# A change to a kernel

A Trainium2 kernel in raw Bass. Each change is traced through the code before it is run; then its result is given, and at the end why.

## The inputs

From the reference program:

~~~python
kernel_name = 'mk_adaln_ffn_d2_seqx_r4_a1afc7'
~~~

The reference program's inputs, by name, type and shape:

~~~text
x: float32 [32, 64, 1024]
cond_128: float32 [32, 128]
fside_S_0: float32 [64]
L0_cond_weight: float32 [64, 16, 9]
L0_cond_c_weight: float32 [64, 128]
L0_ffn_weight: float32 [1024, 1024]
L0_ffn_bias: float32 [1024]
L0_ffn_lora_A: float32 [3, 16, 1024]
L0_ffn_lora_B: float32 [3, 1024, 16]
L0_ffn_lora_start_indices: int32 [4]
L1_cond_W0: float32 [128, 128]
L1_cond_b0: float32 [128]
L1_cond_W1: float32 [128, 128]
L1_cond_b1: float32 [128]
L1_cond_W2: float32 [128, 8]
L1_cond_b2: float32 [8]
L1_cond_weight: float32 [8, 64, 64, 1]
L1_cond_bias_k: float32 [8, 64]
L1_ffn_A: float32 [64, 16, 1024]
L1_ffn_B: float32 [64, 1024, 16]
L1_ffn_Wr: float32 [64, 1024]
~~~

## The kernel

This version passes the check below. Parts that the changes do not touch are left out, as marked.

~~~python
from contextlib import ExitStack
import concourse.bass as bass
from concourse import mybir
# ... lines 4 to 9 stand in the diff
P = 128
NB, C, L = 32, 64, 1024
GROUPS = 4
GB = NB // GROUPS
NT = GB * C // P
TOK = NT * P
CG, CI, TAPS = 4, 16, 9
PH = 8
Q = L // PH
NCH = L // P
HALF = 512
KR_E, RANK, TOPK = 64, 16, 16
LORA = 3 * 16
FIRST = (("ident", 128), ("cond", 32), ("c_weight", 64), ("fside", 1), ("frow", 64), ("b0", 1), ("b1", 1), ("w2", 8), ("b2", 8))
LATER = (("mix_b", 64), ("batch_row", 32), ("adapter", 1), ("one", 1), ("mix_w", 512))
LORA_LO = 64
LORA_M = LORA_LO + LORA
# ... lines 27 to 45 left out
def adaln_ffn_kernel(nc, conv_x, x, taps, pieces, first_consts, hidden_w, later_consts, lora_a, lora_b,
                     starts, wr, expand, spread, out):
    with ExitStack() as ctx:
        def sb(name, shape, dt=F32):
            return ctx.enter_context(nc.sbuf_tensor(name, shape, dt))
        def sem(name):
            return ctx.enter_context(nc.semaphore(name))
# ... lines 53 to 55 left out
        x1 = sb("x1", [P, NT, L])
# ... lines 57 to 62 left out
        partial = sb("partial", [P, 2, HALF])
        toep = sb("toep", [P, CG, 2, P])
        ones = sb("ones", [P, P])
        cond_bc = sb("cond_bc", [P, GB, C])
        mixb_bc = sb("mixb_bc", [P, GB, C])
        agg = sb("agg", [P, NT, C])
# ... lines 69 to 76 stand in the diff
        lora_s2 = sb("lora_s2", [P, TOK], F32R)
        lora_mask = sb("lora_mask", [P, NB])
        top = sb("top", [P, NT, 16])
        left = sb("left", [P, 2, NT, KR_E])
        expd = sb("expd", [P, NT, KR_E])
        gate = sb("gate", [P, NT, KR_E])
        stat = sb("stat", [P, 3, NT])
# ... lines 84 to 88 left out
        hid = sb("hid", [P, 2, NB])
        ctx_t = sb("ctx_t", [P, GB])
        biases = sb("biases", [NB, 2, C])
        att = sb("att", [NB, 3, KC])
        attstat = sb("attstat", [NB, 3])
        att_t = sb("att_t", [P, NB])
        att_pair = sb("att_pair", [P, NB // 2, KC])
        def columns(tile, names, name):
            at = 0
            for n, w in names:
                if n == name:
                    return tile[:, at:at + w]
                at += w
        ident, cond_t, cw_t, fs, frow, b0s, b1s, w2s, b2s = (columns(consts1, FIRST, n) for n, _ in FIRST)
# ... lines 103 to 108 stand in the diff
        w1s = gate[:, 2:4, :].rearrange("p t e -> p (t e)")
        hidden_stage = gate[:, :, :].rearrange("p t e -> p (t e)")
        att_diag = expd[:, :, :].rearrange("p t e -> p (t e)").rearrange("p (b k) -> p b k", k=KC)
        reached = left[:, 0, 0:2, :].rearrange("p t e -> p (t e)").rearrange("p (n b) -> p n b", b=NB)
        count = left[:, 0, 2, :].rearrange("p (n b) -> p n b", b=NB)
        lora_b_stage = x1[:, 1, :]
        diag = x1[0:C, 2, 0:GB * C].rearrange("p (b c) -> p b c", b=GB)
        banks = [ctx.enter_context(nc.psum_tensor(f"bank{i}", [P, HALF], F32)) for i in range(8)]
# ... lines 117 to 119 left out
        s_later = sem("s_later")
        s_starts = sem("s_starts")
        s_lora_a = sem("s_lora_a")
        s_lora_b = sem("s_lora_b")
        s_wr = sem("s_wr")
        s_ones = sem("s_ones")
# ... lines 126 to 129 left out
        s_p_att = sem("s_p_att")
# ... lines 131 to 136 left out
        s_const_hi = sem("s_const_hi")
# ... lines 138 to 140 left out
        s_adapter = sem("s_adapter")
        s_const_lo = sem("s_const_lo")
# ... lines 143 to 165 left out
        s_conv = sem("s_conv")
        s_lora_h = sem("s_lora_h")
# ... lines 168 to 173 stand in the diff
        s_mix = sem("s_mix")
        s_item = sem("s_item")
# ... lines 176 to 186 left out
        s_gate_hi = sem("s_gate_hi")
        s_gates_out = sem("s_gates_out")
# ... lines 189 to 194 stand in the diff
        def step_used(eng, g, n):
            if n < 14:
# ... lines 197 to 240 left out
        def _(sp):
            def load_raw(r, piece):
                sp.dma_start(raw[:, r % RAWS, :], pieces[piece]).then_inc(s_raw[r % RAWS], 16)
# ... lines 244 to 246 left out
            def load_x(g, th, h):
                cols = slice(h * HALF, (h + 1) * HALF)
# ... lines 249 to 254 left out
            def store(g, t, h, read):
                sp.wait_ge(s_o, g * 22 + read)
                cols = slice(h * HALF, (h + 1) * HALF)
# ... lines 258 to 265 left out
            def cond_bias(g):
                sp.wait_ge(s_item, g * ITEMS + CONV0 + GB)
# ... lines 268 to 270 left out
            def mix_bias(g):
                sp.wait_ge(s_item, g * ITEMS + MIX0 + NCH)
# ... lines 273 to 275 left out
            def first_raw(n):
                sp.dma_start(raw_first(n), pieces[n]).then_inc(s_raw[n % 3], 16)
            def load_weights(unit, i):
                piece = (0, 0, 16, 16)[unit] + (0, 4, 2, 6)[i] + unit % 2
                sp.dma_start(raw_weights(unit, i), pieces[piece]).then_inc(s_comb_in[i], 16)
            def keep_weights(unit, step):
                i = (0, 1, 3, 2)[step]
                at = (0, 0, 8, 8)[unit] + 2 * step + unit % 2
                sp.wait_ge(s_comb_lo, 4 * unit + step + 1)
                sp.dma_start(kept[at, 0], kept_hi(unit, i).bitcast(F32)).then_inc(s_comb[i], 16)
                sp.dma_start(kept[at, 1], kept_lo(unit, i).bitcast(F32)).then_inc(s_comb[i], 16)
# ... lines 287 to 294 left out
            sp.dma_start(hidden_stage, hidden_w).then_inc(s_hidden_w, 16)
# ... lines 296 to 299 left out
            sp.dma_start(starts_i[:, :], starts.to_broadcast([P, 4])).then_inc(s_starts, 16)
            first_raw(1)
            sp.dma_start(consts2[:, :], later_consts).then_inc(s_later, 16)
            sp.dma_start(lora_a_raw, lora_a).then_inc(s_lora_a, 16)
            first_raw(2)
            sp.dma_start(lora_b_stage, lora_b).then_inc(s_lora_b, 16)
            sp.dma_start(wr_raw, wr).then_inc(s_wr, 16)
            def first_group():
# ... lines 308 to 314 left out
                next_raw(4)
                sp.wait_ge(s_lo, CONV0 + GB)
# ... lines 317 to 323 stand in the diff
                    for th in range(2):
                        load_x(0, th, h)
                next_raw(6)
                next_raw(7)
                sp.wait_ge(s_out_ctx, 16)
# ... lines 329 to 333 left out
                for i in range(4):
                    sp.wait_ge(s_comb_in[i], 16)
# ... lines 336 to 351 left out
                for i in range(4):
                    sp.wait_ge(s_comb_in[i], 32)
# ... lines 354 to 379 left out
            def group(g, last):
# ... lines 381 to 421 left out
                if g == 1:
                    for i in range(4):
                        sp.wait_ge(s_comb[i], 32 * 4)
# ... lines 425 to 458 left out
            for i in range(4):
                sp.wait_ge(s_stored[i], 32 * GROUPS)
        @block.gpsimd
# ... lines 462 to 471 stand in the diff
                    nonlocal step
                    ins.then_inc(s_adapter, 1)
                    step += 1
                    if wait:
                        pool.wait_ge(s_adapter, step)
                pool.wait_ge(s_later, 16)
                pool.wait_ge(s_starts, 16)
                then(pool.tensor_copy(starts_f[:, :], starts_i[:, :]))
                for n in range(4):
                    then(pool.tensor_scalar(reached[:, n, :], brow, starts_f[:, n:n + 1], None, ALU.is_ge), n == 3)
                low, high, least = count[:, 0, :], count[:, 1, :], lora_mask[:, :]
                then(pool.tensor_scalar(low, reached[:, 0, :], -1.0, 2.0, ALU.mult, ALU.add))
                then(pool.tensor_tensor(low, low, reached[:, 1, :], ALU.mult))
                then(pool.tensor_tensor(low, low, reached[:, 0, :], ALU.add))
                then(pool.tensor_tensor(high, reached[:, 3, :], low, ALU.subtract), False)
                then(pool.tensor_scalar(least, reached[:, 2, :], 3.0, None, ALU.mult))
# ... lines 488 to 494 stand in the diff
                for k in range(KC):
                    weight = att_pair[:, at, k:k + 1].to_broadcast([P, NT, C])
                    matrix = mixw[:, k:k + 1, :].to_broadcast([P, NT, C])
                    if k == 0:
                        pool.tensor_tensor(agg[:, :, :], weight, matrix, ALU.mult).then_inc(s_agg, 1)
                    else:
                        pool.tensor_tensor(agg_part[:, :, :], weight, matrix, ALU.mult).then_inc(s_agg, 1)
                        pool.wait_ge(s_agg, step + 2 * k)
                        pool.tensor_tensor(agg[:, :, :], agg[:, :, :], agg_part[:, :, :], ALU.add).then_inc(s_agg, 1)
                        pool.wait_ge(s_agg, step + 2 * k + 1)
            def onto_diagonal():
                for b in range(2):
# ... lines 507 to 522 stand in the diff
        def _(act):
            load_taps(act, 0)
            load_taps(act, 2)
            act.dma_start(consts1[:, :], first_consts).then_inc(s_first, 16)
            def split_raw(g, n):
                r = RAW_AT[n]
                raw_landed(act, g, r)
                act.activation(piece_hi[:, n % SLOTS, :], raw[:, r % RAWS, :], ACT.Copy).then_inc(s_piece_hi, 1)
            def split_hi(g, item, to, of):
                act.wait_ge(s_item, g * ITEMS + item + 1)
                act.activation(to, of, ACT.Copy).then_inc(s_hi, 1)
            def conv_hi(g, b):
                split_hi(g, CONV0 + b, u_conv(u_hi, b), u_conv(work, b))
            def sums_hi(g, at):
                for i, done in ((S1, 1), (S2, 3), (S4, 4), (S3, 4)):
                    act.wait_ge(s_sum, g * 8 - 8 + at + done)
                    of = (quarter(1, 1), quarter(0, 0), quarter(1, 0), quarter(0, 1))[i]
                    act.activation(sum_part(v_hi, i), of, ACT.Copy).then_inc(s_sum_hi, 1)
            def first_product(g, stage, to):
# ... lines 542 to 544 left out
                    act.wait_ge(s_o, g * 22)
                for s in range(2):
                    won(act, g, stage, 0, s)
# ... lines 548 to 556 stand in the diff
            def gates_exp(g):
                act.wait_ge(s_topk, 7 * g + 3)
                for t in range(NT):
                    act.activation(expd[:, t, :], left[:, 1, t, :], ACT.Exp,
                                   bias=stat[:, 0, t:t + 1]).then_inc(s_exp, 1)
            def gates_out(g, bank):
                act.wait_ge(s_gate_t, g + 1)
                act.activation(gate_t, banks[bank][0:KR_E, :], ACT.Copy).then_inc(s_gate_hi, 1)
                act.wait_ge(s_gate_hi, g + 1)
                act.dma_start(gates, gate_t).then_inc(s_gates_out, 16)
            def spread_gates(c):
                rows = gates[c * 8:(c + 1) * 8, None, :].to_broadcast([8, RANK, TOK])
                act.dma_start(gate_x[:, c % GATES, :], rows).then_inc(s_gate_x[c % GATES], 16)
# ... lines 570 to 573 left out
            def combined_hi(unit, step):
                i = (0, 1, 3, 2)[step]
                act.wait_ge(s_comb_sum, 4 * unit + step + 1)
                act.activation(kept_hi(unit, i), raw_weights(unit, i), ACT.Copy).then_inc(s_comb_hi, 1)
            def first_group():
                def hidden(n):
# ... lines 580 to 582 left out
                    act.activation(hid[:, n, :], banks[0][:, 0:NB], ACT.Gelu, bias=(b0s, b1s)[n]).then_inc(s_hid, 1)
                def spread_first():
                    act.wait_ge(s_p_ctx_bc, 1)
                    act.activation(cond_bc[:, :, :].rearrange("p b c -> p (b c)"), banks[1][:, :],
                                   ACT.Copy).then_inc(s_ctx_bc, 1)
                def biases_out(n, ready, step, done):
                    act.wait_ge(ready, step)
                    act.dma_start(spread[n:n + 1, :].rearrange("a (b c) -> (a b) c", c=C), biases[:, n, :]).then_inc(done, 16)
                def mix_bias():
                    act.wait_ge(s_out_mixb, 16)
                    act.dma_start(mixb_bc[:, :, :].rearrange("p b c -> p (b c)"),
                                  spread[1:2, 0:GB * C].to_broadcast([P, GB * C])).then_inc(s_mixb_bc, 16)
                def logits_exp():
                    act.wait_ge(s_att, 1)
# ... lines 597 to 608 stand in the diff
                    if n >= SLOTS:
                        piece_used(act, n - SLOTS)
                    act.activation(piece_hi[:, n % SLOTS, :], raw_first(n), ACT.Copy).then_inc(s_piece_hi, 1)
                hidden(0)
                spread_first()
                for b in range(GB):
# ... lines 615 to 621 left out
                    if b == 4:
                        split_first(1)
# ... lines 624 to 630 stand in the diff
                split_first(4)
# ... lines 632 to 637 stand in the diff
                    combined_hi(0, step)
                split_first(7)
# ... lines 640 to 681 left out
            def group(g, last):
# ... lines 683 to 688 left out
                        act.wait_ge(s_conv, g * GB + 1)
                        split_raw(g, 3)
# ... lines 691 to 696 stand in the diff
                next_split(15)
                for i, c in enumerate(CHUNKS):
# ... lines 699 to 731 left out
            first_group()
            for g in range(1, GROUPS):
# ... lines 734 to 740 stand in the diff
                dve.tensor_tensor(piece_lo[:, n % SLOTS, :], raw[:, r % RAWS, :],
                                  piece_hi[:, n % SLOTS, :].bitcast(F32), ALU.subtract).then_inc(s_piece_lo, 1)
            def split_lo(g, item, to, of, hi):
                dve.wait_ge(s_hi, g * ITEMS + item + 1)
                dve.tensor_tensor(to, of, hi, ALU.subtract).then_inc(s_lo, 1)
            def conv_item(b, bank):
                bias = cond_bc[:, b:b + 1, :].rearrange("p a (g o) -> p (a g) o", g=CG)
                dve.tensor_tensor(u_conv(work, b),
                                  banks[bank][:, :].rearrange("p (g j o) -> p g j o", g=CG, j=PH),
                                  bias[:, :, None, :].to_broadcast([P, CG, PH, CI]), ALU.add).then_inc(s_item, 1)
            def conv_lo(g, b):
                split_lo(g, CONV0 + b, u_conv(u_lo, b), u_conv(work, b), u_conv(u_hi, b).bitcast(F32))
            def masked(g, bank):
                dve.wait_ge(s_lora_h, g + 1)
                mask = lora_mask[0:LORA_M, bass.ds(g * GB, GB)]
                dve.tensor_tensor(lora_h[0:LORA_M, :].rearrange("p (b c) -> p b c", b=GB),
# ... lines 757 to 766 stand in the diff
            def add_partial(bank, s, done):
                dve.tensor_tensor(partial[:, s, :], partial[:, s, :], banks[bank][:, :], ALU.add).then_inc(done, 1)
            def mix_item(g, i, c, bank):
                dve.wait_ge(s_mix, g * NCH + i + 1)
                dve.tensor_tensor(work[:, c, :], banks[bank][:, :], mixb_bc[:, :, :].rearrange("p b c -> p (b c)"),
                                  ALU.add).then_inc(s_item, 1)
            def mix_lo(g, i, c):
                split_lo(g, MIX0 + i, v_lo[:, c, :], work[:, c, :], v_hi[:, c, :].bitcast(F32))
            def choose(g, bank):
                dve.wait_ge(s_score_n, g + 1)
                scores = left[:, 1, :, :]
                dve.tensor_reduce(scores.rearrange("p t e -> p (t e)"),
                                  banks[bank][:, :].rearrange("p (t a e) -> p t e a", t=NT, a=2), AX_X,
                                  ALU.add).then_inc(s_topk, 1)
# ... lines 781 to 786 left out
                dve.tensor_scalar(stat[:, 0, :], top[:, :, 0:1].rearrange("p t a -> p (t a)"), -1.0, None,
                                  ALU.mult).then_inc(s_topk, 1)
# ... lines 789 to 805 left out
                for t in range(NT):
                    last = dve.scalar_tensor_tensor(out=expd[:, t, :], in0=left[:, 1, t, :], scalar=NEG,
                                                    in1=expd[:, t, :], op0=ALU.is_equal, op1=ALU.mult,
                                                    accum_out=stat[:, 1, t:t + 1])
                last.then_inc(s_topk, 1)
                dve.wait_ge(s_topk, 7 * g + 7)
                dve.reciprocal(stat[:, 2, :], stat[:, 1, :]).then_inc(s_recip, 1)
                dve.wait_ge(s_recip, g + 1)
                for t in range(NT):
                    dve.tensor_scalar(gate[:, t, :], expd[:, t, :], stat[:, 2, t:t + 1], 2.0, ALU.mult,
                                      ALU.mult).then_inc(s_gate, 1)
            def gated(g, c, bank):
                dve.wait_ge(s_h, g * NCH + c + 1)
                dve.wait_ge(s_gate_x[c % GATES], g * (16 * NCH // GATES) + 16 * (c // GATES + 1))
                dve.tensor_tensor(work[:, c, :], banks[bank][:, :], gate_x[:, c % GATES, :], ALU.mult).then_inc(s_item, 1)
            def gated_lo(g, c):
                split_lo(g, H0 + c, u_lo[:, c, :], work[:, c, :], u_hi[:, c, :].bitcast(F32))
            def combine(unit, part=None):
                b11, b12, b21, b22 = (raw_weights(unit, i) for i in range(4))
                if part != 1:
                    for i in range(4):
                        dve.wait_ge(s_comb_in[i], 16 * (unit + 1))
                    dve.tensor_tensor(b11, b12, b11, ALU.subtract).then_inc(s_comb_sum, 1)
                    dve.tensor_tensor(b12, b22, b12, ALU.subtract).then_inc(s_comb_sum, 1)
# ... lines 830 to 832 left out
                dve.tensor_tensor(b22, b22, b11, ALU.subtract).then_inc(s_comb_sum, 1)
                dve.wait_ge(s_comb_sum, 4 * unit + 3)
                dve.tensor_tensor(b21, b21, b22, ALU.subtract).then_inc(s_comb_sum, 1)
            def combined_lo(unit, step):
                i = (0, 1, 3, 2)[step]
                dve.wait_ge(s_comb_hi, 4 * unit + step + 1)
                dve.tensor_tensor(kept_lo(unit, i), raw_weights(unit, i), kept_hi(unit, i).bitcast(F32),
                                  ALU.subtract).then_inc(s_comb_lo, 1)
            def first_group():
                def context():
                    dve.wait_ge(s_first, 16)
                    dve.wait_ge(s_p_ctx, 1)
                    dve.tensor_scalar(ctx_t[0:C, :], banks[3][0:C, 0:GB], fs[0:C], None, ALU.add).then_inc(s_ctx, 1)
                    dve.wait_ge(s_ctx, 1)
                    dve.tensor_tensor(diag, ident[0:C, None, 0:C].to_broadcast([C, GB, C]),
                                      ctx_t[0:C, :, None].to_broadcast([C, GB, C]), ALU.mult).then_inc(s_ctx, 1)
# ... lines 849 to 854 stand in the diff
                def softmax():
                    dve.wait_ge(s_att_exp, 1)
                    dve.reciprocal(attstat[:, 2:3], attstat[:, 1:2]).then_inc(s_att, 1)
                    dve.wait_ge(s_att, 2)
                    dve.tensor_scalar(att[:, 1, :], att[:, 0, :], attstat[:, 2:3], None, ALU.mult).then_inc(s_att, 1)
                    dve.wait_ge(s_att, 3)
                    dve.tensor_tensor(att_diag[0:NB], ident[0:NB, 0:NB, None].to_broadcast([NB, NB, KC]),
                                      att[:, 1, None, :].to_broadcast([NB, NB, KC]), ALU.mult).then_inc(s_mixb, 1)
                def mix_weights():
                    dve.wait_ge(s_p_att, 1)
                    dve.tensor_copy(att_t[0:KC, :], banks[6][0:KC, 0:NB]).then_inc(s_mixb, 1)
                    dve.wait_ge(s_p_att, 2)
                    both = banks[5][:, 0:NB * KC].rearrange("p (t b k) -> p t b k", b=2, k=KC)
                    dve.tensor_copy(att_pair[0:C], both[0:C, :, 0, :])
                    dve.tensor_copy(att_pair[C:P], both[C:P, :, 1, :]).then_inc(s_att, 1)
                def mix_bias():
# ... lines 871 to 877 stand in the diff
                    dve.tensor_tensor(to, of, hi.bitcast(F32), ALU.subtract).then_inc(s_const_lo, 1)
                def split_first(n):
                    dve.wait_ge(s_piece_hi, n + 1)
                    dve.tensor_tensor(piece_lo[:, n % SLOTS, :], raw_first(n),
                                      piece_hi[:, n % SLOTS, :].bitcast(F32), ALU.subtract).then_inc(s_piece_lo, 1)
                for b in range(GB):
# ... lines 884 to 888 left out
                    conv_item(b, 4 + b % 4)
                    if b:
# ... lines 891 to 896 stand in the diff
                        softmax_max()
                    if b == 6:
# ... lines 899 to 904 left out
                mix_weights()
                const_lo(1)
# ... lines 907 to 913 stand in the diff
                lora_rest(0)
                combine(0, 1)
# ... lines 916 to 920 left out
                for h in range(2):
                    for t in range(NT):
                        dve.wait_ge(s_x[2 * (t // 2) + h], 16)
                        dve.wait_ge(s_ffn, h * NT + t + 1)
                        add(banks[4 * h + t][:, :], t, h, s_f)
# ... lines 926 to 984 left out
            def group(g, last):
# ... lines 986 to 993 left out
                def sum_lo(at, i):
                    done = (1, 2, 4, 3)[i]
                    dve.wait_ge(s_sum_hi, g * 8 - 8 + at + done)
                    of = (quarter(1, 1), quarter(0, 0), quarter(1, 0), quarter(0, 1))[i]
# ... lines 998 to 1160 left out
        def _(pe):
            pe.wait_ge(s_ones, 1)
            for _ in range(WARM_UP):
                pe.matmul(banks[7][:, 0:P], ones[:, :], ones[:, :], start=True, stop=True)
            def product(to, left_hi, left_lo, right_hi, right_lo, first, last):
                pe.matmul(to, left_hi, right_hi, start=first, stop=False)
                pe.matmul(to, left_hi, right_lo, start=False, stop=False)
                return pe.matmul(to, left_lo, right_hi, start=False, stop=last)
            def split_done(g, item):
                pe.wait_ge(s_lo, g * ITEMS + item + 1)
            def columns_piece(n, c):
                return (piece_hi[:, n % SLOTS, c * HALF:(c + 1) * HALF], piece_lo[:, n % SLOTS, c * HALF:(c + 1) * HALF])
            def conv(b, bank, cg):
                for h in range(2):
                    mm = pe.matmul(banks[bank][:, cg * P:(cg + 1) * P], conv_in[:, b, cg, h:h + Q],
                                   toep[:, cg, 1 - h, :], start=(h == 0), stop=(h == 1))
                return mm
            def lora_first(g, bank):
                for k in range(NCH):
                    for part in (u_hi, u_lo):
# ... lines 1181 to 1191 stand in the diff
                    mm = pe.matmul(banks[bank][:, t * P:(t + 1) * P], x1[:, t, c * P:(c + 1) * P],
                                   blockdiag[:, t, :], start=True, stop=True)
                mm.then_inc(s_mix, 1)
            def score(g, i, c, bank):
                split_done(g, MIX0 + i)
                pe.matmul(banks[bank][:, :], wr_r[:, c, :], v_hi[:, c, :], start=(i == 0), stop=False)
                mm = pe.matmul(banks[bank][:, :], wr_r[:, c, :], v_lo[:, c, :], start=False, stop=(i == NCH - 1))
                if i == NCH - 1:
                    mm.then_inc(s_score, 1)
            def h_part(c, n, bank, ks, order):
                for k in ks:
                    cols = slice(k * P, (k + 1) * P)
# ... lines 1204 to 1218 left out
            def first_group():
                def context():
                    pe.wait_ge(s_first, 16)
                    pe.matmul(banks[3][0:C, 0:GB], cw_t, cond_t[:, 0:GB], start=True, stop=True).then_inc(s_p_ctx, 1)
# ... lines 1223 to 1239 left out
                def mix_weights():
                    pe.wait_ge(s_mixb, 1)
                    pe.wait_ge(s_item, CONV0 + 7)
                    pe.transpose(banks[6][0:KC, 0:NB], att[:, 1, :], ident[0:NB, 0:NB]).then_inc(s_p_att, 1)
                    pe.matmul(banks[5][:, 0:NB * KC], ones[0:NB, :], att_diag[0:NB].rearrange("p b k -> p (b k)"),
                              start=True, stop=True).then_inc(s_p_att, 1)
                def mix_bias():
                    pe.wait_ge(s_mixb, 2)
                    pe.wait_ge(s_later, 16)
                    pe.wait_ge(s_item, CONV0 + 5)
                    pe.matmul(banks[4][0:NB, 0:C], att_t[0:KC, :], mixb[0:KC, :], start=True, stop=True).then_inc(s_p_att, 1)
                def piece_ready(n):
                    pe.wait_ge(s_piece_lo, n + 1)
                def ffn_piece(n):
                    h, j = n // 4, n % 4
                    piece_ready(n)
# ... lines 1256 to 1261 stand in the diff
                                         u_lo[:, k, t * P:(t + 1) * P], *columns_piece(n, c), k == 0, False)
# ... lines 1263 to 1276 stand in the diff
                        piece_ready(8 + c)
                        if c == 7:
# ... lines 1279 to 1312 left out
                pe.wait_ge(s_const_lo, 1)
                lora_first(0, 4)
                ffn_piece(3)
                pe.wait_ge(s_lora_masked, 1)
                for n in range(4, 8):
                    ffn_piece(n)
                for i in range(NCH + LAG):
                    if i < NCH:
                        if i == 0:
                            pe.wait_ge(s_bd, 2)
# ... lines 1323 to 1357 left out
            def group(g):
# ... lines 1359 to 1399 left out
                split_done(g, CONV0 + 7)
                pe.wait_ge(s_o, g * 22)
# ... lines 1402 to 1429 stand in the diff
                    if c >= 6 and ks[0] == 0:
                        pe.wait_ge(s_item, g * ITEMS + H0 + c - 5)
                    h_part(c, 14 + c, H_BANKS[c], ks, CHUNKS if c == 0 else range(NCH))
                for i in range(NCH + LAG):
                    if i < NCH:
                        if i == 0:
                            pe.wait_ge(s_bd, 2 * g + 2)
# ... lines 1437 to 1476 left out
def kernel(x, cond_128, fside_S_0, L0_cond_weight, L0_cond_c_weight, L0_ffn_weight, L0_ffn_bias,
# ... lines 1478 to 1492 left out
    rows = np.arange(P)
    adapter = (rows % LORA_LO) // RANK
    def side_by_side(names, parts):
        for (name, width), part in zip(names, parts, strict=True):
# ... lines 1497 to 1533 left out
~~~

## The check

Each version is built for the chip and then run in the instruction-level simulator with its race detector on. The run must end, and the outputs must be finite and agree with the reference within bounds. A version can fail by a data race, a semaphore race, a deadlock, NaN or inf, wrong values, a read of memory that it has not written, or a refusal by the build. The simulator fills memory that was never written with NaN and refuses most reads of bytes that still belong to an earlier tile.

## Change 1, to the kernel above

~~~diff
--- before.py
+++ after.py
@@ -4,6 +4,7 @@
 F32 = mybir.dt.float32
 F32R = mybir.dt.float32r
 I32 = mybir.dt.int32
+U32 = mybir.dt.uint32
 ALU = mybir.AluOpType
 ACT = mybir.ActivationFunctionType
 AX_X = mybir.AxisListType.X
@@ -69,8 +70,8 @@
         agg_part = sb("agg_part", [P, NT, C])
         blockdiag = sb("blockdiag", [P, NT, P])
         lora_a_r = sb("lora_a_r", [P, PH, LORA_M], F32R)
-        lora_m1 = sb("lora_m1", [P, L], F32R)
-        lora_m2 = sb("lora_m2", [P, L], F32R)
+        lora_m = sb("lora_m", [P, 4, HALF], F32R)
+        lora_row = sb("lora_row", [P, NB // 2], U32)
         wr_r = sb("wr_r", [P, NCH, P], F32R)
         small = sb("small", [P, TOK])
         lora_s1 = sb("lora_s1", [P, TOK], F32R)
@@ -103,6 +104,9 @@
         mixb, brow, acol, ecol, mixw = (columns(consts2, LATER, n) for n, _ in LATER)
         mixw = mixw.rearrange("p (k c) -> p k c", c=C)
         lora_h, score_t, gate_t = small, small, small[0:KR_E, :]
+        place = ones[:, :]
+        place_r = place.bitcast(F32R)
+        lora_m1, lora_m2 = (lora_m[:, 2 * n:2 * n + 2, :].rearrange("p s n -> p (s n)") for n in range(2))
         lora_a_raw = small[:, 0:PH * LORA].rearrange("p (k m) -> p k m", m=LORA)
         wr_raw = blockdiag[:, :, :].rearrange("p t n -> p (t n)").rearrange("p (k m) -> p k m", m=KR_E)
         w0s = gate[:, 0:2, :].rearrange("p t e -> p (t e)")
@@ -168,6 +172,14 @@
         s_lora_masked = sem("s_lora_masked")
         s_lora_s = sem("s_lora_s")
         s_lora_lo = sem("s_lora_lo")
+        s_lora_rest = sem("s_lora_rest")
+        s_lora_placed = sem("s_lora_placed")
+        s_lora_rows = sem("s_lora_rows")
+        s_gather = [sem(f"s_gather{slot}") for slot in range(4)]
+        s_described = sem("s_described")
+        s_row = sem("s_row")
+        s_rows = sem("s_rows")
+        s_place = sem("s_place")
         s_ffn = sem("s_ffn")
         s_fin = sem("s_fin")
         s_bd = sem("s_bd")
@@ -189,6 +201,7 @@
         s_gate_x = [sem(f"s_gate_x{n}") for n in range(GATES)]
         s_h = sem("s_h")
         gates = nc.dram_tensor("gates", (KR_E, TOK), F32, kind="Internal").ap()
+        lora_rows = nc.dram_tensor("lora_rows", (2, 160, HALF), F32, kind="Internal").ap()
         kept = nc.dram_tensor("kept", (16, 2, P, L), F32, kind="Internal").ap()
         def raw_landed(eng, g, r):
             eng.wait_ge(s_raw[r % RAWS], g * (16 * 10) + 16 * (r // RAWS - 1))
@@ -317,7 +330,7 @@
                 for i in range(4):
                     load_weights(0, i)
                 next_raw(5)
-                sp.wait_ge(s_const_hi, 4)
+                sp.wait_ge(s_const_hi, 3)
                 sp.wait_ge(s_const_lo, 3)
                 sp.wait_ge(s_p_ctx_bc, 1)
                 for h in range(2):
@@ -462,10 +475,7 @@
         def _(pool):
             pool.memset(ones[:, :], 1.0).then_inc(s_ones, 1)
             pool.memset(lora_a_r[:, :, :].bitcast(F32), 0.0).then_inc(s_ones, 1)
-            pool.memset(lora_s2[:, :].bitcast(F32), 0.0).then_inc(s_ones, 1)
-            pool.wait_ge(s_ones, 3)
-            pool.memset(lora_s2[96:P, :].bitcast(F32), 1.0).then_inc(s_ones, 1)
-            pool.wait_ge(s_ones, 4)
+            pool.memset(lora_s1[:, :].bitcast(F32), 0.0).then_inc(s_ones, 1)
             def adapters():
                 step = 0
                 def then(ins, wait=True):
@@ -488,7 +498,66 @@
                 then(pool.tensor_tensor(high, high, reached[:, 2, :], ALU.mult))
                 then(pool.tensor_tensor(high, high, least, ALU.add))
                 then(pool.tensor_tensor(high, high, low, ALU.add))
-                then(pool.tensor_scalar(lora_mask[:, :], high, 2.0, acol, ALU.subtract, ALU.is_equal))
+                then(pool.tensor_scalar(lora_mask[:, :], high, 2.0, acol, ALU.subtract, ALU.is_equal), False)
+                least_row, quarter_row, row = (stat[:, 1, n:n + 1] for n in range(3))
+                then(pool.tensor_scalar(low, high, 2.0, 0.0, ALU.subtract, ALU.max), False)
+                then(pool.tensor_scalar(least_row, acol, 3.0, 2.0, ALU.is_ge, ALU.mult), False)
+                then(pool.tensor_scalar(quarter_row, acol, 2.0, 32.0, ALU.is_ge, ALU.mult))
+                pool.wait_ge(s_row, 1)
+                then(pool.tensor_tensor(row, quarter_row, stat[:, 0, 0:1], ALU.add), False)
+                then(pool.tensor_scalar(low, low, least_row, 48.0, ALU.max, ALU.mult))
+                then(pool.tensor_scalar(low, low, row, None, ALU.add))
+                for b in range(2):
+                    rows = slice(b * C, (b + 1) * C)
+                    then(pool.tensor_copy(lora_row[rows, :], low[rows, :].rearrange("p (t b) -> p t b", b=2)[:, :, b]))
+            def placement():
+                first, second = agg_part[:, 0, 0:RANK], agg_part[:, 0, RANK:2 * RANK]
+                halves = place_r[:, :].rearrange("p (b j) -> p b j", b=2)
+                pool.wait_ge(s_p_att, 2)
+                pool.memset(place[:, :], 0.0).then_inc(s_place, 1)
+                pool.tensor_tensor(first, ident[:, 0:RANK], ident[:, RANK:2 * RANK], ALU.add).then_inc(s_place, 1)
+                pool.tensor_tensor(second, ident[:, LORA_LO:LORA_LO + RANK],
+                                   ident[:, LORA_LO + RANK:LORA_LO + 2 * RANK], ALU.add).then_inc(s_place, 1)
+                pool.wait_ge(s_place, 3)
+                for n in range(2):
+                    pool.tensor_tensor(halves[:, :, n * RANK:(n + 1) * RANK],
+                                       first[:, None, :].to_broadcast([P, 2, RANK]),
+                                       ident[:, None, 2 * RANK:3 * RANK].to_broadcast([P, 2, RANK]),
+                                       ALU.add).then_inc(s_place, 1)
+                pool.tensor_tensor(halves[:, :, 2 * RANK:3 * RANK], second[:, None, :].to_broadcast([P, 2, RANK]),
+                                   ident[:, None, LORA_LO + 2 * RANK:LORA_M].to_broadcast([P, 2, RANK]),
+                                   ALU.add).then_inc(s_place, 1)
+                pool.tensor_copy(halves[:, :, LORA:LORA + 2],
+                                 ident[:, None, LORA:LORA + 1].to_broadcast([P, 2, 2])).then_inc(s_place, 1)
+                pool.wait_ge(s_place, 7)
+            def store_rows():
+                pool.wait_ge(s_const_hi, 2)
+                pool.wait_ge(s_const_lo, 2)
+                for h in range(2):
+                    cols = slice(h * HALF, (h + 1) * HALF)
+                    by_adapter = lora_rows[h, 0:3 * LORA, :].rearrange("(a j) n -> a j n", a=3)
+                    for part, rows in ((0, lora_m1[0:LORA, cols]), (1, lora_m2[LORA_LO:LORA_M, cols]),
+                                       (2, lora_m1[0:LORA, cols])):
+                        pool.dma_start(by_adapter[:, part * RANK:(part + 1) * RANK, :],
+                                       rows.bitcast(F32)).then_inc(s_rows, 16)
+                    pool.dma_start(lora_rows[h, 3 * LORA:3 * LORA + 1, :],
+                                   lora_m1[LORA:LORA + 1, cols].bitcast(F32)).then_inc(s_rows, 16)
+                    pool.dma_start(lora_rows[h, 3 * LORA + 1:3 * LORA + 2, :],
+                                   lora_m2[LORA_M:LORA_M + 1, cols].bitcast(F32)).then_inc(s_rows, 16)
+                    pool.dma_start(lora_rows[h, 3 * LORA + 2:3 * LORA + RANK, :],
+                                   lora_m1[LORA + 1:LORA + RANK - 1, cols].bitcast(F32)).then_inc(s_rows, 16)
+                pool.wait_ge(s_rows, 16 * 12)
+            described = 0
+            def gather(g, h, t, slot):
+                nonlocal described
+                at = g * NT + t
+                pool.indirect_dma_start(lora_m[:, slot, :].bitcast(F32), None,
+                                        lora_rows.rearrange("h r n -> (h r) n"),
+                                        bass.IndirectOffsetOnAxis(ap=lora_row[:, at:at + 1], axis=0),
+                                        element_offset=h * 160 * HALF,
+                                        engine_sem=s_described).then_inc(s_gather[slot], 16)
+                described += 1
+                pool.wait_ge(s_described, described)
             def mix_weights(g):
                 at = slice(g * NT, (g + 1) * NT)
                 step = g * (2 * KC - 1)
@@ -507,16 +576,33 @@
                     rows = slice(b * C, (b + 1) * C)
                     pool.tensor_copy(blockdiag[rows, :, rows], agg[rows, :, :]).then_inc(s_bd, 1)
             adapters()
+            store_rows()
+            for t in range(NT):
+                gather(0, 0, t, (t + 2) % 4)
+            placement()
             pool.wait_ge(s_att, 4)
             mix_weights(0)
             pool.wait_ge(s_const_lo, 3)
             pool.memset(blockdiag[:, :, :], 0.0).then_inc(s_ones, 1)
-            pool.wait_ge(s_ones, 5)
+            pool.wait_ge(s_ones, 4)
             for g in range(GROUPS):
                 pool.wait_ge(s_conv, g * GB + 1)
                 onto_diagonal()
+                if g == 0:
+                    pool.wait_ge(s_ffn, 4)
+                    for t in range(NT):
+                        gather(0, 1, t, t)
+                    pool.wait_ge(s_ffn, 8)
+                else:
+                    for pair in range(2):
+                        pool.wait_ge(s_ffn, g * 8 + 2 * pair + 2)
+                        for s in range(2):
+                            gather(g, 1 - pair, 2 + s, 2 * pair + s)
                 if g < GROUPS - 1:
-                    pool.wait_ge(s_ffn, g * 8 + 1)
+                    for pair in range(2):
+                        pool.wait_ge(s_ffn, g * 8 + 2 * pair + 6)
+                        for s in range(2):
+                            gather(g + 1, 1 - pair, s, 2 * pair + s)
                     pool.wait_ge(s_bd, 2 * g + 2)
                     mix_weights(g + 1)
         @block.scalar
@@ -548,9 +634,15 @@
                     act.activation(partial[:, s, :], banks[to[s]][:, :], ACT.Copy).then_inc(s_partial, 1)
             def lora_parts(g):
                 act.wait_ge(s_lora_masked, g + 1)
-                act.activation(lora_s1[0:LORA_M, :], lora_h[0:LORA_M, :], ACT.Identity,
-                               bias=ecol[0:LORA_M, 0:1]).then_inc(s_lora_s, 1)
-                act.activation(lora_s2[LORA_LO:LORA_M, :], lora_h[0:LORA, :], ACT.Copy).then_inc(s_lora_s, 1)
+                act.activation(lora_s2[0:LORA_LO, :], lora_h[0:LORA_LO, :], ACT.Identity,
+                               bias=ecol[0:LORA_LO, 0:1]).then_inc(s_lora_s, 1)
+            def lora_placed(g, bank):
+                act.wait_ge(s_lora_placed, g + 1)
+                for b in range(2):
+                    rows = slice(b * C, (b + 1) * C)
+                    of = banks[bank][rows, :].rearrange("p (t b c) -> p t b c", b=2, c=C)[:, :, b, :]
+                    act.activation(lora_s1[rows, :].rearrange("p (t b c) -> p t b c", b=2, c=C)[:, :, b, :], of,
+                                   ACT.Copy).then_inc(s_lora_rows, 1)
             def score_out(g, bank):
                 act.wait_ge(s_score, g + 1)
                 act.activation(score_t[:, :], banks[bank][:, :], ACT.Copy).then_inc(s_score_t, 1)
@@ -597,12 +689,11 @@
                     act.activation(att[:, 0, :], banks[2][0:NB, 0:KC], ACT.Exp, bias=attstat[:, 0:1],
                                    accum_out=attstat[:, 1:2]).then_inc(s_att_exp, 1)
                 def const_hi(n):
-                    if n != 2:
-                        act.wait_ge((s_lora_a, s_lora_b, None, s_wr)[n], 16)
+                    act.wait_ge((s_lora_a, s_lora_b, s_wr)[n], 16)
                     if n == 0:
-                        act.wait_ge(s_ones, 4)
-                    to, of = ((lora_a_r[:, :, 0:LORA], lora_a_raw), (lora_m1[:, :], lora_b_stage),
-                              (lora_m2[0:LORA_LO, :], x1[0:LORA_LO, 1, :]), (wr_r[:, :, 0:KR_E], wr_raw))[n]
+                        act.wait_ge(s_ones, 3)
+                    to, of = ((lora_a_r[:, :, 0:LORA], lora_a_raw), (lora_m1, lora_b_stage),
+                              (wr_r[:, :, 0:KR_E], wr_raw))[n]
                     act.activation(to, of, ACT.Copy).then_inc(s_const_hi, 1)
                 def split_first(n):
                     act.wait_ge(s_raw[n % 3], 16 * (n // 3 + 1))
@@ -624,7 +715,7 @@
                     if b == 5:
                         const_hi(0)
                         logits_exp()
-                for n in range(1, 4):
+                for n in range(1, 3):
                     const_hi(n)
                 split_first(2)
                 split_first(3)
@@ -632,6 +723,7 @@
                 biases_out(1, s_mixb, 3, s_out_mixb)
                 mix_bias()
                 lora_parts(0)
+                lora_placed(0, 5)
                 split_first(5)
                 split_first(6)
                 for step in range(4):
@@ -691,6 +783,7 @@
                 first_product(g, 0, (4, 5))
                 sums_hi(g, 0)
                 lora_parts(g)
+                lora_placed(g, 0)
                 next_split(8)
                 next_split(9)
                 next_split(14)
@@ -734,7 +827,7 @@
                 group(g, g == GROUPS - 1)
         @block.vector
         def _(dve):
-            dve.wait_ge(s_ones, 4)
+            dve.wait_ge(s_ones, 3)
             def split_raw(g, n):
                 r = RAW_AT[n]
                 dve.wait_ge(s_piece_hi, g * RAWS_G + (5 + r))
@@ -757,10 +850,14 @@
                                   banks[bank][0:LORA_M, :].rearrange("p (b c) -> p b c", b=GB),
                                   mask[:, :, None].to_broadcast([LORA_M, GB, C]), ALU.mult).then_inc(s_lora_masked, 1)
             def lora_rest(g):
-                dve.wait_ge(s_lora_s, 2 * g + 1)
+                dve.wait_ge(s_lora_s, g + 1)
                 dve.wait_ge(s_lora_masked, g + 1)
-                dve.tensor_tensor(lora_s2[0:LORA, :], lora_h[0:LORA, :], lora_s1[0:LORA, :].bitcast(F32),
-                                  ALU.subtract).then_inc(s_lora_lo, 1)
+                rest = left[LORA_LO:LORA_M].rearrange("p a t e -> p (a t e)")
+                dve.tensor_tensor(rest, lora_h[0:LORA, :], lora_s2[0:LORA, :].bitcast(F32),
+                                  ALU.subtract).then_inc(s_lora_rest, 1)
+                dve.wait_ge(s_lora_rest, g + 1)
+                dve.tensor_tensor(lora_s2[LORA_LO:LORA_M, :], lora_h[LORA_LO:LORA_M, :], rest,
+                                  ALU.add).then_inc(s_lora_lo, 1)
             def add(of, t, h, done):
                 half = x1[:, t, h * HALF:(h + 1) * HALF]
                 dve.tensor_tensor(half, half, of, ALU.add).then_inc(done, 1)
@@ -849,6 +946,12 @@
                 def rest_of_context():
                     dve.wait_ge(s_p_ctx, 2)
                     dve.tensor_copy(biases[:, 0, :], banks[2][0:NB, 0:C]).then_inc(s_ctx, 1)
+                def row_numbers():
+                    dve.wait_ge(s_later, 16)
+                    dve.scalar_tensor_tensor(out=left[:, 1, 0:2, :].rearrange("p t e -> p (t e)").rearrange(
+                        "p (n b) -> p n b", b=NB), in0=ident.rearrange("p (n b) -> p n b", b=NB), scalar=1.0,
+                        in1=brow[:, None, :].to_broadcast([P, P // NB, NB]), op0=ALU.mult, op1=ALU.mult,
+                        accum_out=stat[:, 0, 0:1]).then_inc(s_row, 1)
                 def softmax_max():
                     dve.wait_ge(s_p_logit, 1)
                     dve.tensor_reduce(attstat[:, 0:1], banks[2][0:NB, 0:KC], AX_X, ALU.max, negate=True).then_inc(s_att, 1)
@@ -871,7 +974,7 @@
                     dve.wait_ge(s_p_att, 3)
                     dve.tensor_copy(biases[:, 1, :], banks[4][0:NB, 0:C]).then_inc(s_mixb, 1)
                 def const_lo(n):
-                    dve.wait_ge(s_const_hi, (1, 2, 4)[n])
+                    dve.wait_ge(s_const_hi, n + 1)
                     to, of, hi = ((lora_a_r[:, :, LORA_LO:LORA_M], lora_a_raw, lora_a_r[:, :, 0:LORA]),
                                   (lora_m2[LORA_LO:P, :], x1[LORA_LO:P, 1, :], lora_m1[LORA_LO:P, :]),
                                   (wr_r[:, :, KR_E:P], wr_raw, wr_r[:, :, 0:KR_E]))[n]
@@ -891,6 +994,7 @@
                         conv_lo(0, b - 1)
                     if b == 1:
                         rest_of_context()
+                        row_numbers()
                     if b == 4:
                         split_first(0)
                     if b == 5:
@@ -907,7 +1011,7 @@
                 const_lo(2)
                 split_first(3)
                 mix_bias()
-                dve.wait_ge(s_adapter, 14)
+                dve.wait_ge(s_adapter, 22)
                 split_first(4)
                 combine(0, 0)
                 masked(0, 4)
@@ -1181,11 +1285,13 @@
                         mm = pe.matmul(banks[bank][0:LORA_M, :], lora_a_r[:, k, :], part[:, k, :],
                                        start=(k == 0 and part is u_hi), stop=(k == NCH - 1 and part is u_lo))
                 mm.then_inc(s_lora_h, 1)
-            def lora_second(h, t, bank, start):
-                pe.matmul(banks[bank][:, :], lora_s1[0:LORA_M, t * P:(t + 1) * P],
-                          lora_m1[0:LORA_M, h * HALF:(h + 1) * HALF], start=start, stop=False)
-                pe.matmul(banks[bank][:, :], lora_s2[0:LORA_M + 1, t * P:(t + 1) * P],
-                          lora_m2[0:LORA_M + 1, h * HALF:(h + 1) * HALF], start=False,
+            def lora_place(g, bank):
+                pe.wait_ge(s_lora_lo, g + 1)
+                pe.matmul(banks[bank][:, :], place_r[0:LORA_M, :], lora_s2[0:LORA_M, :], start=True,
+                          stop=True).then_inc(s_lora_placed, 1)
+            def lora_second(gathered, t, slot, bank, start):
+                pe.wait_ge(s_gather[slot], gathered)
+                pe.matmul(banks[bank][:, :], lora_s1[:, t * P:(t + 1) * P], lora_m[:, slot, :], start=start,
                           stop=True).then_inc(s_ffn, 1)
             def mix(c, bank):
                 for t in range(NT):
@@ -1256,6 +1362,9 @@
                     for t in range(NT):
                         if n == 0:
                             split_done(0, CONV0 + 2 * t + 1)
+                        if n == 3 and t == NT - 1:
+                            pe.wait_ge(s_place, 7)
+                            lora_place(0, 5)
                         for c in range(2):
                             k = 2 * j + c
                             mm = product(banks[4 * h + t][:, :], u_hi[:, k, t * P:(t + 1) * P],
@@ -1263,14 +1372,11 @@
                         if t == NT - 1:
                             mm.then_inc(s_piece_used, 1)
                         if n == 7:
-                            lora_second(1, t, 4 + t, False)
+                            lora_second(32, t, t, 4 + t, False)
                     if n == 3:
-                        pe.wait_ge(s_lora_s, 2)
-                        pe.wait_ge(s_lora_lo, 1)
-                        pe.wait_ge(s_const_hi, 3)
-                        pe.wait_ge(s_const_lo, 2)
+                        pe.wait_ge(s_lora_rows, 2)
                         for t in range(NT):
-                            lora_second(0, t, t, False)
+                            lora_second(16, t, (t + 2) % 4, t, False)
                 order = tuple(range(NCH))
                 def h_of(c, ks):
                     if ks[0] == 0:
@@ -1402,28 +1508,27 @@
                 lora_first(g, 0)
                 sum_ready(1)
                 winograd(4, (2, 3), v_hi, v_lo, sum_of(S1), True)
+                lora_place(g, 0)
                 sum_ready(2)
                 pe.wait_ge(s_partial, g * 4 - 2)
                 winograd(6, (4, 5), v_hi, v_lo, sum_of(S2), True)
                 sum_ready(3)
-                pe.wait_ge(s_lora_masked, g + 1)
+                pe.wait_ge(s_lora_rows, 2 * g + 2)
                 winograd(8, (1, 0), v_hi, v_lo, sum_of(S4), False)
-                pe.wait_ge(s_lora_s, 2 * g + 2)
-                pe.wait_ge(s_lora_lo, g + 1)
-                for s in range(2):
-                    lora_second(1, s, 1 - s, False)
+                for s in range(2):
+                    lora_second(g * 32 + 16, s, s, 1 - s, False)
                 sum_ready(4)
                 pe.wait_ge(s_f, g * 24 + 6)
                 winograd(10, (2, 3), v_hi, v_lo, sum_of(S3), True)
                 for s in range(2):
-                    lora_second(0, s, 6 + s, False)
+                    lora_second(g * 32 + 16, s, 2 + s, 6 + s, False)
                 pe.wait_ge(s_f, g * 24 + 8)
                 for s in range(2):
-                    lora_second(1, 2 + s, 4 + s, True)
+                    lora_second(g * 32 + 32, 2 + s, s, 4 + s, True)
                 pe.wait_ge(s_f, g * 24 + 12)
                 winograd(12, (1, 0), u_hi, u_lo, block_of(1, 1), False)
                 for s in range(2):
-                    lora_second(0, 2 + s, 1 - s, False)
+                    lora_second(g * 32 + 32, 2 + s, 2 + s, 1 - s, False)
                 def h_of(c, ks):
                     if ks[0] == 0 and c:
                         raw_ready(14 + c)
~~~

### Trace

1. Hunks in order:
   - U32 is added.
   - `lora_m1`/`lora_m2` become views of `lora_m` [P,4,HALF], and `lora_row` [P,16] is new.
   - `place` aliases `ones`.
   - Eleven semaphores and DRAM `lora_rows` (2,160,512) are added.
   - SP waits `s_const_hi` 3.
   - Pool memsets `lora_s1` instead of `lora_s2`, computes row indices, builds a placement matrix, stores the table and gathers rows.
   - ACT `lora_parts` shrinks and `lora_placed` is new.
   - `const_hi` goes from 4 items to 3.
   - DVE `lora_rest` gets two ops, and `row_numbers` is new.
   - `s_adapter` 14 becomes 22.
   - PE gains `lora_place` (bank 5, later bank 0), and `lora_second` becomes one matmul per block.

2. Space. `lora_m` is 4·512·4 = 8192 B, equal to the two old tensors. `lora_row` adds 64 B. Nothing to total.

3. `s_ones`. Pool increments for `ones`, `lora_a_r` and `lora_s1`, making 3, then `blockdiag` makes 4. DVE and `const_hi(0)` wait 3, and the later Pool wait is 4. `s_const_hi` is incremented for n = 0, 1, 2. SP waits 3, `const_lo(n)` waits n+1, and `store_rows` waits 2. These agree on the printed lines.

4. `s_adapter`. The old sequence is 1 copy, 4 compares, 3 on `low`, `high`, `least`, 3 on `high` and the mask, making 14. Added are `low`, `least_row`, `quarter_row`, `row`, two on `low` and two copies, making 22. `then` waits on the running total, so un-waited ops are covered by the next wait. `row` uses no wait, but the next op does not read it, and the op after that follows a full wait.

5. Index values. `row_numbers` sums ident·brow, giving brow[p, p%32]. If `batch_row` is 0..31 (its host line is left out), this is p%32. `adapter = (rows % LORA_LO) // RANK`, so acol is 0..3 in each 64.
   - For p%64 = 5, row = 5. For 40, acol is 2 and row = 32+8 = 40. For 50, row = 32+18 = 50. So row = p%64.
   - `low` is max(adapter,0) for acol < 3 and max(adapter,2) = 2 for acol 3, times 48.
   - Partition 50 gets 96+50 = 146. Partition 40 with adapter 1 gets 88. The range is 0..159, inside the 160 rows.
   - The copy splits items as (t b), so column g·NT+t with half b is item 2(g·NT+t)+b.

6. Does every table row get written? Per h, three DMAs write [3,16,512] views from 48 rows, covering rows 0..143. Then come 144, 145, and 146..159 from `lora_m1[49:63]`, which is 14 rows. Six DMAs by two halves is 12, and `s_rows` is waited at 192. The unequal shapes match by element order, as `spread_gates` does with [8,16,TOK]. The sources are complete: `lora_m1` by `const_hi(1)`, `lora_m2[64:P]` by `const_lo(1)`. `lora_m2[0:64]` is no longer written by `const_hi`, and `store_rows` does not read it.

7. Does the placement match? Columns j = 0..15 and 16..31 sum ident columns 0..47 by rank, giving the rounded h. Columns 32..47 take rows 64..111. Columns 48 and 49 take row 48, where `ecol` supplied the one.
   - The table parts are b hi, b lo, b hi, then bias hi (row 48) and bias lo (row 112).
   - The products are hi·hi, hi·lo, lo·hi and the bias twice split. That is the old sum.
   - Unselected adapters are zeroed by the mask.
   - `lora_s1` keeps zeros off the diagonal blocks, since `lora_placed` writes only [rows b, :, b, :].

8. `lora_rest` operands. The first op reads `lora_h[0:48]` and `lora_s2[0:48]`, both in quadrant 0, and writes `left[64:112]`, whose free size is 2·4·64 = 512. The second op reads `lora_h[64:112]` and `rest`, both starting at 64. The Trainium skill warns of Vector inputs in different quadrants; that does not arise here. The second op waits `s_lora_rest` g+1, which satisfies the same-engine read-after-write. Is `left` still used by Pool as `reached`/`count`? DVE waited `s_adapter` 22 first.

9. `ones` overwritten. Placement waits `s_p_att` 2, whose second increment is the `ones[0:NB, :]` matmul. All earlier PE uses precede it, and matmuls finish in order. Later uses inside left-out lines cannot be seen. Pool reads `ident` without waiting `s_first`, but `s_p_att` follows `context`'s wait on PE. `s_place` counts 3+2+1+1 = 7. `agg_part` is free until `mix_weights(0)`.

10. Gather slots and semaphores.
    - Group 0, h = 0 uses slot (t+2)%4 and brings each slot to 16. PE waits 16 on that same slot.
    - Pool waits `s_ffn` 4 and gathers h = 1 into slot t, giving 32. PE waits 32.
    - The prefetch for group 1 runs after `s_ffn` 6 and 8: pair 0 has h = 1, t = s, slot s; pair 1 has h = 0, slot 2+s. The count is 48 = 1·32+16.
    - In group 1, after 10 and 12, t = 2+s follows, giving 64 = 32+32.
    - Group 3 waits 26 and 28 and ends at 128.
    - PE's order is (h1,t0/1,slot s), (h0,slot 2+s), (h1,t2/3,slot s), (h0,slot 2+s), the same order. Each slot has one DMA outstanding per wait, so the shared-semaphore warning for DMAs does not bite.

11. Is the first gather safe over `lora_m1`/`lora_m2`? Their readers are `const_lo(1)` (`s_const_lo` 2) and the 12 DMAs (192), all waited on Pool.

12. First-group deadlock? `ffn_piece(3)` at t = 3 waits `s_place` 7 and `s_lora_lo` 1. The chain is `lora_rest` on ACT `lora_parts`, on `masked`, on `lora_first`, which PE issued before `ffn_piece(3)`. ACT has issued `split_first(4)` already. `s_place` needs `store_rows`, which needs `const_lo(1)`, earlier on DVE. `s_row` comes at b = 1. ACT `lora_placed(0,5)` blocks `split_first(5)` only until the place matmul, which needs no `split_first` above `split_first(4)`. No cycle.

13. Bank 5. DVE's reads for `att_pair` precede `lora_rest` on DVE, which waited its own semaphore. ACT's reads end with `s_lora_rows` 2, waited before `lora_second`, hence before `ffn_piece(4)` writes banks 4..7. PE meanwhile writes bank 3.

14. Later groups. `lora_place(g,0)` overwrites bank 0 after `s_lora_lo`, past `masked`'s read. ACT reads bank 0 until `s_lora_rows` 2g+2, waited before `winograd(8, (1, 0)`. `winograd(6)` uses banks 4 and 5. `lora_s1` is rewritten after `s_lora_placed`, behind the previous group's `lora_second` calls.

15. Could PE now wait too early? `s_lora_lo` moved from after `winograd(8)` to before `winograd(6)`. ACT reaches `lora_parts` after `first_product(g, 0)` and `sums_hi`, and PE has no printed dependence the other way. DVE's position of `lora_rest(g)` in the group is left out. If DVE adds stage-6 products before it, a cycle would exist; no printed line shows that.

16. Pool later waits: `onto_diagonal` comes before any `s_ffn` wait, and `mix_weights(g+1)` after; of Pool's semaphores, PE's `mix` waits directly only on `s_bd`. No cycle.

17. Weighing: counts, slots, indices and banks agree. The riskiest new access is the gather into `lora_m`, closed by `pool.wait_ge(s_ffn, g * 8 + 2 * pair + 2)` and `pe.wait_ge(s_gather[slot], gathered)`. The remaining doubt is a hang through the left-out DVE group order, or a left-out host constant. The forecast is a pass.

Verdict before the run: it passes the check (chance of passing: 77 in 100).

### Result

The version failed with a data race.

~~~text
RaceCondition: Serialization hazard (Pool instruction with Q7 core 4 reading SBUF partitions 64-79 then Pool instruction with Q7 core 0 reading SBUF partitions 64-79): the earlier instruction completes at semaphore $182 >= 16 and engine Pool has only waited for $182 >= 0 when the current instruction issues; two Q7 cores both reading, or both writing, the same 16 SBUF partitions at the same time can corrupt data and hang the Pool engine (seen on trn2 hardware). Make the Pool engine wait for the earlier instruction's completion before it issues the current one.
Earlier instruction:
I-644 :  PL DMACopy out=[dt.float32@lora_m_set+1024:[[2048, 128], [1, 512]]] in=[dt.float32@lora_rows_set:[[512, 320], [1, 512]], dt.uint32@lora_row_set:[[16, 128], [1, 1]], R[Pool_last_index_642]] queue=qPoolDynamic mode=Copy oob_is_err=True cce_op=AluOpType.bypass single_packet=False ant_dge_precooked=False  update:S[s_gather2]+=16 update:S[s_described]++1
Current instruction:
I-703 :  PL TensorCopy out=[dt.float32@blockdiag_set+32832:[[512, 64], [128, 4], [1, 64]]] in=[dt.float32@agg_set+16384:[[256, 64], [1, 256]]]  update:S[s_bd]++1
~~~

## Trying a fix

No trace step compares which Q7 core reads a partition. Semaphore $182 is `s_gather2`. I-644 is the first `gather(0, 0, t, (t + 2) % 4)`, with t = 0 and slot 2; its index operand `lora_row[:, at:at + 1]` starts at partition 0, so core 4 reads partitions 64-79. I-703 is the b = 1 copy in `onto_diagonal`, whose operand starts at 64, so core 0 reads them. Pool waited `s_described`, never `s_gather`. Change 1's gathers in front of `onto_diagonal()` set this off. Before group g's copies each slot has received 32g + 16, so Pool can wait for that. The same slip stands in reverse: the next gather follows the b = 1 copy with only an `s_ffn` wait, while `s_bd` 2g + 2 is awaited after the gathers. Both sides need a wait; `mix_weights` and `placement` start at partition 0 and need none.

~~~diff
--- before.py
+++ after.py
@@ -588,5 +588,8 @@
             for g in range(GROUPS):
                 pool.wait_ge(s_conv, g * GB + 1)
+                for slot in range(4):
+                    pool.wait_ge(s_gather[slot], g * 32 + 16)
                 onto_diagonal()
+                pool.wait_ge(s_bd, 2 * g + 2)
                 if g == 0:
                     pool.wait_ge(s_ffn, 4)
~~~

The four waits cover every gather issued before the diagonal copies: 16, 48, 80 and 112 per slot for groups 0 to 3. The `s_bd` wait covers both copies before the next gather. All counted increments come from instructions Pool has already issued, so no cycle arises, and no space changes. The main risk is a second fault hidden by the first, in the new index, placement or gather code or in the left-out group order. Chance of passing: 77 in 100.

The patched version passed the check.

The run confirms that the `s_gather` waits together with the early `s_bd` wait clear the check; neither of the two was tested alone, and the patched version was not run on a chip. The patch cures the fault with real completion waits. It gives up overlap: `onto_diagonal()` waits for the prefetched rows, and the next gathers wait for both copies. The old `pool.wait_ge(s_bd, 2 * g + 2)` before `mix_weights(g + 1)` is now redundant.

## Why change 1 failed

The rule comes from the message: where two Pool instructions have different Q7 cores both reading, or both writing, the same 16 partitions, Pool must wait for the completion of the earlier one before it issues the later one. The gather also increments `s_described`, but the checker does not take that as completion.

The hazard of two cores on the same 16 partitions is real on trn2; whether the reported pair meets it on a chip is unclear. `pool.wait_ge(s_ones, 4)` lies between, and by the Trainium skill's GPSIMD page a core starts an instruction after its share of the previous one; whether that memset or `s_described` proves the reads finished is not printed.

Before the change no gather existed.

The trace in hindsight. Step 16 is the place where the order of Pool's instructions was looked at. Its "`onto_diagonal` comes before any `s_ffn` wait" holds within one trip, and its "No cycle" was right, but it asked only about a cycle and did not look across trips. Four gathers precede the loop, and the prefetch `gather(g + 1, 1 - pair, s, 2 * pair + s)` precedes the next trip's `onto_diagonal()`.

Steps 10 and 17 checked `s_gather` only as PE's wait and never asked whether Pool itself had waited for the gathers to complete. No step named `pool.wait_ge(s_described, described)`, the only wait inside `gather`. Setting `lora_row[:, at:at + 1]`, start 0, against `agg[rows, :, :]`, start 64 for b = 1, would have shown the shifted core map.

No step visited the reverse pair, copy then gather, either. The patched version orders it too, but no run showed that pair failing.

Step 10 says that the first prefetch runs after `s_ffn` 6 and 8; Pool has by then already passed `pool.wait_ge(s_ffn, 8)`, so the 6 decides nothing.

To carry over. When a change adds Pool gathers next to Pool compute instructions whose operands start at another partition, map the Q7 cores of each from its start. Wherever two different cores would both read, or both write, the same 16 partitions, check that Pool waits for the completion of the earlier instruction, gather or compute, before it issues the later one.
